# A change to a kernel

A Trainium2 kernel in raw Bass. Each change is traced through the code before it is run; then its result is given, and at the end why.

## The inputs

From the reference program:

~~~python
kernel_name = 'mk_xattn_ffn_d2_seqx_r8_4cc5ed'
~~~

The reference program's inputs, by name, type and shape:

~~~text
x: float32 [32, 128, 128]
ctx_1024: float32 [32, 128, 128]
mask_BxSxS2_ik1: int32 [32, 128, 128]
L0_xattn_Wq: float32 [128, 128]
L0_xattn_Wk: float32 [128, 128]
L0_xattn_Wv: float32 [128, 128]
L0_xattn_Wo: float32 [128, 128]
L0_ffn_W1: float32 [512, 128]
L0_ffn_b1: float32 [512]
L0_ffn_W2: float32 [128, 512]
L0_ffn_b2: float32 [128]
L1_xattn_Wq: float32 [128, 128]
L1_xattn_bq: float32 [128]
L1_xattn_Wk: float32 [32, 128]
L1_xattn_bk: float32 [32]
L1_xattn_Wv: float32 [32, 128]
L1_xattn_bv: float32 [32]
L1_xattn_Wo: float32 [128, 128]
L1_xattn_bo: float32 [128]
L1_xattn_ln_g: float32 [128]
L1_xattn_ln_b: float32 [128]
L1_ffn_wg_red: float32 [16, 128]
L1_ffn_wg: float32 [8, 16]
L1_ffn_w1: float32 [8, 128, 512]
L1_ffn_b1: float32 [8, 512]
L1_ffn_w2: float32 [8, 512, 128]
L1_ffn_b2: float32 [8, 128]
~~~

## The kernel

This version passes the check below. Parts that the changes do not touch are left out, as marked.

~~~python
from contextlib import ExitStack
from functools import partial
import numpy as np
import concourse.bass as bass
from concourse import mybir
ALU = mybir.AluOpType
ACT = mybir.ActivationFunctionType
AX = mybir.AxisListType
F32 = mybir.dt.float32
BF16 = mybir.dt.bfloat16
F16 = mybir.dt.float16
I32 = mybir.dt.int32
B, S, D = 32, 128, 128
HEADS, DK = 16, 8
# ... lines 15 to 22 left out
BODY = 6
AHEAD = 8
START = -4
EARLY = 8
NB = (B - AHEAD) // BODY
# ... lines 28 to 38 left out
GROUPS = ((0, 2), (2, 8), (8, 16), (16, 20), (20, 24), (24, 28), (28, 32))
# ... lines 40 to 52 left out
def build(nc, a, out):
    ctx = ExitStack()
    with ctx:
# ... lines 56 to 58 left out
        def sem(name):
            if name not in sems:
                sems[name] = ctx.enter_context(nc.semaphore(name))
            return sems[name]
# ... lines 63 to 70 left out
        XNT, VAL = bank[5][:, 0:PAIR], bank[5][:, PAIR:2 * PAIR]
# ... lines 72 to 115 left out
        mask = sb("mask", [128, BODY, 128], BF16)
        swapped = sb("swapped", [128, BODY, 128], BF16)
# ... lines 118 to 133 left out
        Vc = sb("Vc", [128, BODY, HEADS * VCOL])
# ... lines 135 to 143 left out
        omv = sb("omv", [128, BODY, 2])
        orstd = sb("orstd", [128, BODY])
# ... lines 146 to 165 left out
        wgs = sb("wgs", [EXPERTS, 2, GATE])
        mstats = sb("mstats", [128, B, 6])
        mmv = sb("mmv", [128, B, 2])
        mrstd = sb("mrstd", [128, B])
        mshift = sb("mshift", [128, B])
        spent = P32[:, 0:2, :].rearrange("p c n -> p (c n)")
        past = spent[0:1, 0:2 * BLOCKS * EXPERTS].rearrange("p (i n e) -> p i n e", i=2, e=EXPERTS)
        lg = sb("lg", [128, TURNS, 2, EXPERTS])
        ex = sb("ex", [128, TURNS, 2, EXPERTS])
        cand = sb("cand", [128, 2, EXPERTS])
        product = sb("product", [128, 2, EXPERTS])
        chosen = sb("chosen", [128, TURNS, 2, EXPERTS], F16)
        both = sb("both", [128, EXPERTS], F16)
        sums = sb("sums", [128, TURNS, EXPERTS], F16)
        regions = sb("regions", [128, EXPERTS])
        top = sb("top", [128, 3, B])
        sloti = sb("sloti", [128, B], I32)
        first = sb("first", [128, 3, EXPERTS + 1])
        blank = sb("blank", [128, EXPERTS, RW])
        zero = blank[:, 0, 0:2 * D]
        nothing = blank[:, 0, 0:PAIR // 2].bitcast(BF16)
        blk = sb("blk", [1, BLOCKS])
        steps = sb("steps", [1, EXPERTS])
        place = sb("place", [1, 3, BLOCKS])
        base = sb("base", [1, BLOCKS], I32)
        ends = sb("ends", [1, EXPERTS], I32)
        expert = sb("expert", [1, BLOCKS], I32)
        before = sb("before", [128, 128], F16)
        onesh = sb("onesh", [128, 128], F16)
        rows_d = nc.dram_tensor("expert_rows", [(EXPERTS + 1) * REGION, RW], F32, kind="Internal").ap()
        xd = a["x"].rearrange("b s d -> s b d")
        maskd = a["mask"].rearrange("b q k -> q b k")
        ctxd = a["ctxT"]
        first_loads = [
            (eye[:], a["eye"]), (W0[:], a["W0"].rearrange("n e m -> e n m")), (cosT[:], a["cosT"]), (sinT[:], a["sinT"]),
            (eyeb[:], a["eyeb"]),
        ]
        other_loads = [
            (wgr[:], a["wg"]), (negI[:], a["negI"]), (upper[:], a["upper"]),
            (W1Q[:], a["W1Q"]), (W1K[:], a["W1K"]), (W1V[:], a["W1V"]),
            (W1X[:, EXPERTS:], a["W1O"]), (W1OT[:], a["W1OT"]), (cols[:, 0:5], a["cols"]),
            (rowsb[:, 0, 0:32], a["bv"].partition_broadcast(128)),
            (rowsb[:, 1, :], a["bo"].partition_broadcast(128)),
            (rowsb[:, 2, :], a["b2"].partition_broadcast(128)),
            (F1b[:], a["F1b"]), (WGR[:], a["WGR"]), (rank[:], a["rank"].partition_broadcast(128)),
            (before[:], a["before"]), (blk[:], a["blk"].rearrange("(o n) -> o n", o=1)),
        ]
        late_loads = [(F1[:], a["F1"]), (F2[:], a["F2"].rearrange("(c p) n -> p c n", p=128))]
        expert_loads = [
            (M1b[:], a["M1b"]),
            (M2b[:].rearrange("p e n -> p (e n)"), a["M2b"].rearrange("e n -> (e n)").partition_broadcast(96)),
# ... lines 217 to 223 stand in the diff
        def p_slot(L, k, half):
            return (2 * (L * B + k % BODY) + half) % SLOTS_OF_P
        def both_pieces(b, s):
            q, k = QSLOT[s], 3 + KSLOT[s]
            return pieces[b][:, q:k + 1:k - q, :]
        body = {}
        def run(step, t):
            body["i"] = t // BODY
            step(t, t % BODY)
        def run_early(step, p):
            if isinstance(p, int) and p >= PAIRS - EARLY:
                run(step, p - (PAIRS - EARLY) - AHEAD)
        def body_loop(eng, step, first=-AHEAD, before=None, end=B + 3, nb=NB):
            for t in range(first, BODY):
                if before and t in before:
                    before[t]()
                run(step, t)
            with eng.Fori(1, nb) as i:
                body["i"] = i
                for j in range(BODY):
                    step(i * BODY + j, j)
            for t in range(nb * BODY, end):
                if before and t in before:
                    before[t]()
                run(step, t)
        def body_steps(step, first, end, before=None):
            for t in range(first, end):
                if before and t in before:
                    before[t]()
                run(step, t)
        def every_pair(step):
            for p in range(PAIRS):
                step(p, p % 2)
        def pair_loop(eng, step):
            for p in range(2):
                step(p, p)
            with eng.Fori(1, (PAIRS - EARLY) // 2) as i:
                for b in range(2):
                    step(i * 2 + b, b)
            for p in range(PAIRS - EARLY, PAIRS):
                step(p, p % 2)
        def is_batch(t):
            return not isinstance(t, int) or 0 <= t < B
        def is_pair(p):
            return not isinstance(p, int) or 0 <= p < PAIRS
        def pair(k):
            return body["i"] * (BODY // 2) + k // 2
        def turn(k):
            return k // 2 % 3
        def turns(k):
            return body["i"] + k // BODY + 1
        def block_loop(eng, step, first, end):
# ... lines 276 to 283 left out
            for j in range(BLOCKS - TURNS, end):
# ... lines 285 to 287 left out
        def _(sp):
            def load_x_chunk(c):
                w = B // X_CHUNKS
                sp.dma_start(X[:, c * w:(c + 1) * w, :], xd[:, c * w:(c + 1) * w, :]).then_inc(sem(f"x_loaded{c}"), 16)
            load_x_chunk(0)
            for dst, src in first_loads:
                sp.dma_start(dst, src).then_inc(sem("first_loaded"), 16)
            def attention(L):
# ... lines 296 to 312 left out
                    read = 4 * P0 if L and isinstance(p, int) and p < 3 else known(4 * (p + P0 - 2))
                    sp.wait_ge(sem("scoresT_ready"), count(read))
                def blank_max(k):
                    p, b = pair(k), turn(k)
                    if is_pair(p):
                        stack_free(p)
                        sp.dma_start(rows_of(Qs[b], MAXROW), nothing).then_inc(sem(f"stacked{L}{b}"), 16)
                def stack_first(k):
                    p, b = pair(k), turn(k)
                    if is_pair(p):
                        high, middle = known(p + P0 + 1), known(3 * (p + P0) + 1)
                        sp.wait_ge(sem("q_high"), high)
                        sp.wait_ge(sem("k_high"), high)
                        sp.wait_ge(sem("q_pieces"), middle)
                        for s in FIRST_SLOTS:
                            sp.dma_start(rows_of(stack[b], s), both_pieces(b, s)).then_inc(sem(f"stacked{L}{b}"), 16)
                def stack_last(k):
                    p, b = pair(k), turn(k)
                    if is_pair(p):
                        middle, low = known(3 * (p + P0) + 1), known(3 * (p + P0) + 3)
                        sp.wait_ge(sem("k_pieces"), middle)
                        for s in LAST_SLOTS:
                            if s == LAST_SLOTS[2]:
                                sp.wait_ge(sem("q_pieces"), low)
                                sp.wait_ge(sem("k_pieces"), low)
                            sp.dma_start(rows_of(stack[b], s), both_pieces(b, s)).then_inc(sem(f"stacked{L}{b}"), 16)
                def swap_mask(k):
                    p, b = pair(k), turn(k)
                    if is_pair(p):
                        slots = slice(k % BODY, k % BODY + 2)
                        sp.wait_ge(sem("mask_made"), known(p + 1))
                        for lo, hi in ((0, TILE), (TILE, 0)):
                            sp.dma_start(swapped[lo:lo + TILE, slots, :], mask[hi:hi + TILE, slots, :]
                                         ).then_inc(sem(f"mask_swapped{b}"), 16)
                def max_rows(t, k):
                    if is_batch(t):
                        sp.wait_ge(sem("negmaxT_ready"), t + T0 + 1)
                        sp.dma_start(rows_of(Qs[turn(k)], MAXROW)[:, :, k % 2 * S:(k % 2 + 1) * S],
                                     negpT[k % 2][:]).then_inc(sem(f"max_rows{L}{k % 2}"), 16)
                def step(t, j):
                    if j % 2 == 0:
                        blank_max(j + 4)
                        stack_first(j + 4)
                    else:
                        stack_last(j + 3)
                    max_rows(t + 1, j + 1)
                    if j % 2 == 1:
                        load_ctx(j + 7)
                        if L:
                            load_adj(j + 5)
                    if L and j % 2 == 0:
# ... lines 364 to 380 stand in the diff
            sp.dma_start(rows_d[0:DUMMIES * 128, 0:2 * D].rearrange("(n p) w -> p n w", p=128),
                         zero.unsqueeze(1).broadcast_to([128, DUMMIES, 2 * D])).then_inc(sem("rows_blank"), 16)
            sp.dma_start(rows_d[0:DUMMIES * 128, 2 * D:RW], a["tails"][0:DUMMIES * 128]).then_inc(sem("rows_blank"), 16)
            sp.dma_start(blank[:, :, 2 * D:RW], a["tails"][DUMMIES * 128:].rearrange("(e p) w -> p e w", p=128)
                         ).then_inc(sem("tails_loaded"), 16)
            body_loop(sp, attention(1))
            sp.wait_ge(sem("tails_loaded"), 16)
            sp.wait_ge(sem("ends_ready"), 1)
            for e in range(EXPERTS // 2):
                row = sp.value_load(ends[0:1, e:e + 1], min_val=0, max_val=(EXPERTS + 1) * REGION - 128)
                sp.dma_start(rows_d[bass.ds(row, 128), :], blank[:, e, :]).then_inc(sem("rows_blank"), 16)
            def first_row(j):
                return sp.value_load(base[0:1, bass.ds(j, 1)], min_val=0, max_val=(EXPERTS + 1) * REGION - 128)
            def load_xn(j, r, row):
                sp.wait_ge(sem("b_transposed"), count(j - TURNS + 1))
                sp.dma_start(XA[r], rows_d[bass.ds(row, 128), 0:D]).then_inc(sem(f"xa_loaded{r}"), 16)
            def load_x(j, r, row):
                sp.wait_ge(sem("b_y_ready"), count(j - TURNS + 1))
                sp.dma_start(XB[r], rows_d[bass.ds(row, 128), D:RW]).then_inc(sem(f"xb_loaded{r}"), 16)
            sp.wait_ge(sem("expert_ready"), 1)
            rows = {r: first_row(r) for r in range(TURNS)}
            sp.wait_ge(sem("rows_blank"), 16 * (2 + EXPERTS))
            sp.wait_ge(sem("scattered"), 16 * B)
            assert BLOCKS // TURNS % 2 == 1 and BLOCKS % TURNS == 0
            def step(j, r, turn):
                if body["entered"]:
                    rows[(r + 1) % TURNS], rows[(r + 2) % TURNS] = first_row(j + 1), first_row(j + 2)
                    body["entered"] = False
                if not isinstance(j, int) or j + TURNS < BLOCKS:
                    if not isinstance(j, int) or j >= 0:
                        rows[r] = first_row(j + TURNS)
                    load_xn(j + TURNS, r, rows[r])
                if not isinstance(j, int) or 0 <= j + 1 < BLOCKS:
                    load_x(j + 1, (r + 1) % TURNS, rows[(r + 1) % TURNS])
            block_loop(sp, step, -TURNS, BLOCKS)
        @block.tensor
        def _(pe):
            pe.wait_ge(sem("first_loaded"), FIRST_LOADED)
            def quantize_sums():
                pe.wait_ge(sem("weights_loaded"), LOADED)
                pe.wait_ge(sem("abs_summed"), 2)
                nc.tensor.matmul(SUMS, ones[:], qred[:], start=True, stop=True).then_inc(sem("abs_total"), 1)
            def attention(L, folds={}):
                T0, P0 = L * B, L * PAIRS
                n_kv = (HEADS, KV1)[L]
                m = n_kv * DK
                NORM = (2, 4)[L]
                WQ, WK, WV, WO = ((W0[:, 0, :], W0[:, 2, :], W0[:, 4, :], W0[:, 5, :]) if L == 0 else
                                  (W1Q[:], W1K[:], W1V[:], W1X[:]))
                def xn_transposes(k):
# ... lines 431 to 495 left out
                def masks_of_scores(k):
                    for r in range(2):
                        for c in range(2):
                            rows_ = (swapped, mask)[c == r][halves(r), k % BODY, :]
# ... lines 500 to 502 left out
                def masks_of_scoresT(k):
                    for c in range(2):
                        for r in range(2):
                            at = r ^ c
                            rows_ = (mask, swapped)[c][halves(r), k % BODY, :]
# ... lines 508 to 558 left out
                def pv(t, half, k):
# ... lines 560 to 566 left out
                    for r in range(2):
                        c = half * 2 + r
                        for i in range(HQ):
                            at = (packed_head(c, i) if L == 0 else c) * VCOL - r * HALF
                            mm = nc.tensor.matmul(PVOUT[VCOL * i:VCOL * (i + 1), half * 128:(half + 1) * 128],
                                                  Vc[:, k % BODY, at:at + VCOL],
# ... lines 573 to 754 left out
            for t in range(-AHEAD, START):
# ... lines 756 to 761 left out
            body_loop(pe, step, START, {B + 1: first_products})
            rest()
            body_loop(pe, early, EARLY - AHEAD, {B + 4: counts}, LAST)
            experts()
        @block.scalar
        def _(act):
            act.wait_ge(sem("ones_set"), 1)
            nc.scalar.activation(warm[:], ones[:, 0:1], ACT.Exp).then_inc(sem("warm"), 1)
            def attention(L):
# ... lines 771 to 792 left out
                def values(k):
                    p = pair(k)
                    if is_pair(p):
                        n_kv = (HEADS, KV1)[L]
                        src = VAL.rearrange("p (b n) -> p b n", b=2)[:, :, 0:n_kv * DK]
                        j = k % BODY
                        act.wait_ge(sem("v_projected"), p + P0 + 1)
                        act.wait_ge(sem("pv_done"), count(4 * (p + P0) - 8))
                        nc.scalar.copy(Vc[:, j:j + 2, 0:n_kv * VCOL].rearrange("p b (h e) -> p b h e", e=VCOL)[:, :, :, 0:DK],
                                       src.rearrange("p b (h d) -> p b h d", d=DK)).then_inc(sem("v_ready"), 1)
# ... lines 803 to 825 left out
                def normalise(k, tiles):
                    p = pair(k)
                    if is_pair(p):
                        if L == 0:
                            group = next(g for g, (_, end) in enumerate(GROUPS) if 2 * p < end) if isinstance(p, int) else len(GROUPS) - 1
# ... lines 831 to 886 left out
            def ffn(early):
# ... lines 888 to 903 left out
                def first_evacs():
                    act.wait_ge(sem("weights_loaded"), LOADED)
# ... lines 906 to 926 left out
            for t in range(-AHEAD, START):
# ... lines 928 to 933 left out
            body_loop(act, step, START, {B + 1: first_evacs}, nb=NB - 1)
            rest()
            body_loop(act, early, EARLY - AHEAD, None, LAST, nb=NB - 1)
# ... lines 937 to 943 left out
        def _(pool):
# ... lines 945 to 972 left out
            def x_group(g):
                lo, end = GROUPS[g]
                pool.wait_ge(sem("x0_stats"), 2 * end)
                x_shift("shifted0", slice(lo, end), end - lo, g)
            def attention(L):
# ... lines 978 to 999 left out
                    if is_batch(t):
                        nm = negmax[:, k % 2]
                        pool.wait_ge(sem("maxima"), 2 * (t + T0) + 2)
                        pool.wait_ge(sem("negmax_transposed"), count(t + T0))
                        nc.gpsimd.tensor_tensor(negp[:, :, 0, :], nm, zero[:, 0:HEADS].rearrange("p (r h) -> p r h", r=2), ALU.add).then_inc(sem("negmax_split"), 1)
                        pool.wait_ge(sem("negmax_split"), 4 * (t + T0) + 1)
                        nc.gpsimd.tensor_tensor(negrest[:], nm, negp[:, :, 0, :], ALU.subtract).then_inc(sem("negmax_split"), 1)
                        nc.gpsimd.tensor_tensor(negp[:, :, 1, :], nm, negp[:, :, 0, :], ALU.subtract).then_inc(sem("negmax_split"), 1)
                        pool.wait_ge(sem("negmax_split"), 4 * (t + T0) + 3)
                        nc.gpsimd.tensor_tensor(negp[:, :, 2, :], negrest[:], negp[:, :, 1, :], ALU.subtract).then_inc(sem("negmax_split"), 1)
                def out_rstd(u):
                    if is_pair(u):
                        tiles = slice(2 * u % BODY, 2 * u % BODY + 2)
                        pool.wait_ge(sem("out_norm1"), 8 * u + 8)
                        pool.wait_ge(sem("attn_added"), count(2 * u + 2 + B - BODY))
                        nc.gpsimd.tensor_tensor(orstd[:, tiles], omv[:, tiles, 1], powers[:, 5:7], ALU.add).then_inc(sem("out_rstd"), 1)
                        pool.wait_ge(sem("out_rstd"), 2 * u + 1)
                        nc.gpsimd.tensor_tensor(orstd[:, tiles], orstd[:, tiles], powers[:, 0:2], ALU.pow).then_inc(sem("out_rstd"), 1)
                def add_bias(k):
                    p = pair(k)
                    if is_pair(p):
                        pool.wait_ge(sem("xn_ready"), 2 * (p + P0) + 2)
                        pool.wait_ge(sem("base_read"), p + 1)
                        x = LX[:, 2 * p:2 * p + 2, :]
                        nc.gpsimd.tensor_tensor(x, x, bias1[:].unsqueeze(1).broadcast_to([128, 2, EXPERTS + 128]), ALU.add
                                                ).then_inc(sem("x_biased"), 1)
                def mean_rstd(u):
                    if is_pair(u):
                        tiles = slice(2 * u, 2 * u + 2)
                        rs = mrstd[:, tiles]
                        pool.wait_ge(sem("m_aggregated"), 2 * u + 2)
                        nc.gpsimd.tensor_tensor(rs, mmv[:, tiles, 1], powers[:, 5:7], ALU.add).then_inc(sem("m_rstd"), 1)
                        pool.wait_ge(sem("m_rstd"), 2 * u + 1)
                        nc.gpsimd.tensor_tensor(rs, rs, powers[:, 0:2], ALU.pow).then_inc(sem("m_rstd"), 1)
                def scattered_at(t):
                    return {B: (), B + 1: (26, 27), B + 2: (), B + 3: (28, 29), B + 4: (30, 31), B + 5: ()}.get(t, (t - 8,))
                def scatter(t):
                    if is_batch(t):
                        pool.wait_ge(sem("slots_ready"), t // 2 + 1)
                        pool.wait_ge(sem("scored"), t // 2 + 1)
                        pool.wait_ge(sem("m_normal"), 2 * (t // 2) + 2)
                        nc.gpsimd.indirect_dma_start(out=rows_d, out_offset=bass.IndirectOffsetOnAxis(ap=sloti[:, t:t + 1], axis=0),
                                                     in_=XR[:, t, :], in_offset=None).then_inc(sem("scattered"), 16)
                def step(t, j):
                    split_max(t + 1, j + 1)
                    k, which = (j + 4, 1) if j % 2 == 0 else (j + 5, 0)
                    if L and j % 2 == 1:
                        out_rstd((t - 3) // 2)
                    cut(k, which)
                    if L == 0:
                        if j % 2 == 0:
# ... lines 1051 to 1058 stand in the diff
                            scatter(25)
                        if j % 2 == 0:
                            add_bias(j + 4)
                        else:
                            mean_rstd((t - 5) // 2)
                        for i in scattered_at(t):
                            scatter(i)
                return step
            step = attention(0)
            for i in range(2):
                nc.gpsimd.memset(stack[i][:].bitcast(F32)[:, :, 0, :], 0.0).then_inc(sem("stacks_cleared"), 1)
            x_group(0)
            x_group(1)
            for t in range(-AHEAD, START):
                run(step, t)
            early = attention(1)
            def ffn_rstd(p, b):
                if is_pair(p):
                    rstd_of("f_xn_ready", p, 2, fmv[:, b], frstd[:, b], 2)
            def ffn_bias(p):
                if is_pair(p):
                    pool.wait_ge(sem("f_xn_ready"), 2 * p + 2)
                    x = X[:, 2 * p:2 * p + 2, :] if isinstance(p, int) else X[:, bass.ds(p * 2, 2), :]
                    nc.gpsimd.tensor_tensor(x, x, rowsb[:, 2:3, :].broadcast_to([128, 2, 128]), ALU.add).then_inc(sem("f_biased"), 1)
            def ffn_step(p, b):
                ffn_rstd(p + 4, b)
                ffn_bias(p + 2)
                run_early(early, p)
                if b == 1:
                    pool.wait_ge(sem("x1_stats"), 4 * p + 4)
                    x_shift("shifted1", slice(2 * p - 2, 2 * p + 2), 4, p // 2)
                    x_deviation(slice(2 * p - 2, 2 * p + 2), p // 2)
            def gate_norm():
                pool.wait_ge(sem("gate_unit"), 2)
                nc.gpsimd.tensor_tensor(wgn[:, 1:2], wgn[:, 0:1], powers[0:EXPERTS, 4:5], ALU.pow).then_inc(sem("gate_norm"), 1)
            body_loop(pool, step, START, {-2: partial(x_group, 2),
                                          B - 7: gate_norm,
                                          B - 1: partial(ffn_rstd, 0, 0), B: partial(ffn_rstd, 1, 1),
                                          B + 1: partial(ffn_rstd, 2, 0), B + 2: partial(ffn_rstd, 3, 1)})
            pool.wait_ge(sem("weights_loaded"), LOADED)
            pool.wait_ge(sem("ln_folded"), 3)
            ffn_bias(0)
            ffn_bias(1)
            every_pair(ffn_step)
            pool.wait_ge(sem("tokens_numbered"), 1)
            body_steps(early, EARLY - AHEAD, LAST)
            def step(j, r, turn):
                pool.wait_ge(sem("b_y_ready"), count(j + 1))
                pool.sem_inc(sem("going_out"), 1)
                at_ = by[r].bitcast(I32)[:, D:D + 1]
                nc.gpsimd.indirect_dma_start(out=out, out_offset=bass.IndirectOffsetOnAxis(ap=at_, axis=0),
# ... lines 1110 to 1114 left out
        def _(dve):
# ... lines 1116 to 1126 left out
            def norm_stats(name, index, n, src, st_, mv_):
                for i in range(n):
                    nc.vector.bn_stats(st_[:, i, :], src(i)).then_inc(sem(name + "_stats"), 1)
# ... lines 1130 to 1133 left out
            def norm_apply(name, index, n, src, mv_, rs_, dst):
                dve.wait_ge(sem(name + "_rstd"), count(2 * (index + 1)))
                for i in range(n):
                    nc.vector.tensor_scalar(dst(i), src(i), mv_[:, i, 0:1], rs_[:, i:i + 1], ALU.subtract, ALU.mult
                                            ).then_inc(sem(name), 1)
            def attention(L, folds={}):
# ... lines 1140 to 1146 left out
                def rotate(k, which):
# ... lines 1148 to 1155 left out
                    for tab, dst, off in ((cosT, rotA, 0), (sinT, rotB, PAIR)):
                        ins = nc.vector.tensor_tensor(
                            dst[which][:].rearrange("p (b s) -> p b s", b=2),
# ... lines 1159 to 1172 left out
                def values(k):
                    p, j = pair(k), k % BODY
                    if is_pair(p):
# ... lines 1176 to 1180 left out
                        src = VAL.rearrange("p (b n) -> p b n", b=2)[:, :, 0:m].rearrange("p b (h d) -> p b h d", d=DK)
                        nc.vector.tensor_tensor(v, src, bias, ALU.add).then_inc(sem("v_ready"), 1)
                def make_mask(k):
# ... lines 1184 to 1188 left out
                    for i in range(2):
                        ins = nc.vector.scalar_tensor_tensor(mask[:, (k + i) % BODY, :], adj[turn(k)][:, i, :], 0.0, upper[:],
# ... lines 1191 to 1210 left out
                def out_stats(t, k):
                    if is_batch(t):
                        dve.wait_ge(sem(f"out_norm{L}"), NORM * t + 2)
                        dve.wait_ge(sem("out_rstd"), count(2 * (t // 2) - BODY + 2))
# ... lines 1215 to 1217 left out
                        nc.vector.bn_aggr(omv[:, k % BODY, :], ostat[:]).then_inc(sem(f"out_norm{L}"), 1)
                def pair_of(t, k):
                    return t // 2 if isinstance(t, int) else pair(k)
                def add_out(t, k):
                    if is_batch(t):
# ... lines 1223 to 1226 left out
                        else:
# ... lines 1228 to 1233 left out
                            nc.vector.scalar_tensor_tensor(LX[:, t, :], OUTX, orstd[:, k % BODY:k % BODY + 1], LX[:, t, :], ALU.mult, ALU.add
# ... lines 1235 to 1245 left out
                    if is_batch(t):
                        dve.wait_ge(sem("attn_added"), t + T0 + 1)
                        nc.vector.bn_stats(mstats[:, t, :], X[:, t, :]).then_inc(sem("m_stats"), 1)
                per = [128, 2, EXPERTS]
                ranked = rank[:].unsqueeze(1).broadcast_to(per)
                def choose(u):
                    if not is_pair(u):
                        return
                    tiles, r = slice(2 * u, 2 * u + 2), u % TURNS
                    dve.wait_ge(sem("attn_added"), 2 * u + 2 + T0)
                    nc.vector.tensor_reduce(top[:, 0, tiles], LOGITS[:, tiles, :], AX.X, ALU.max, negate=True).then_inc(sem("topped"), 1)
                    dve.wait_ge(sem("m_stats"), 2 * u + 2)
                    nc.vector.bn_aggr(mmv[:, 2 * u, :], mstats[:, 2 * u, :]).then_inc(sem("m_aggregated"), 1)
                    dve.wait_ge(sem("topped"), 3 * u + 1)
                    nc.vector.tensor_tensor(lg[:, r], LOGITS[:, tiles, :], top[:, 0, tiles].unsqueeze(2).broadcast_to(per), ALU.add
                                            ).then_inc(sem("logits_centred"), 1)
                    nc.vector.bn_aggr(mmv[:, 2 * u + 1, :], mstats[:, 2 * u + 1, :]).then_inc(sem("m_aggregated"), 1)
                    dve.wait_ge(sem("logits_centred"), u + 1)
                    nc.vector.scalar_tensor_tensor(cand[:], lg[:, r], 0.0, ranked, ALU.is_ge, ALU.mult).then_inc(sem("topped"), 1)
                    dve.wait_ge(sem("topped"), 3 * u + 2)
                    nc.vector.tensor_reduce(top[:, 1, tiles], cand[:], AX.X, ALU.max).then_inc(sem("topped"), 1)
                    dve.wait_ge(sem("topped"), 3 * u + 3)
                    nc.vector.tensor_tensor(chosen[:, r], ranked, top[:, 1, tiles].unsqueeze(2).broadcast_to(per), ALU.is_equal
                                            ).then_inc(sem("chosen_ready"), 1)
                def carry(u):
                    if not is_pair(u):
                        return
                    r = u % TURNS
                    dve.wait_ge(sem("chosen_ready"), u + 1)
                    nc.vector.tensor_tensor(both[:], chosen[:, r, 0, :], chosen[:, r, 1, :], ALU.add).then_inc(sem("summed"), 1)
                    dve.wait_ge(sem("summed"), 2 * u + 1)
                    nc.vector.tensor_tensor(sums[:, (u + 1) % TURNS, :], sums[:, r, :], both[:], ALU.add).then_inc(sem("summed"), 1)
                def mean_shift(u):
                    if is_pair(u):
                        tiles = slice(2 * u, 2 * u + 2)
                        dve.wait_ge(sem("m_rstd"), 2 * u + 2)
                        nc.vector.scalar_tensor_tensor(mshift[:, tiles], mmv[:, tiles, 0], -1.0, mrstd[:, tiles], ALU.mult, ALU.mult
                                                       ).then_inc(sem("m_shifted"), 1)
                def place_of(u):
                    if is_pair(u):
                        dve.wait_ge(sem("ranked"), u + 1)
                        nc.vector.tensor_tensor(product[:], RANKS.rearrange("p (t e) -> p t e", e=EXPERTS), chosen[:, u % TURNS],
                                                ALU.mult).then_inc(sem("ranks_read"), 1)
                        dve.wait_ge(sem("ranks_read"), u + 1)
                        with nc.allow_low_precision("row numbers are exact"):
                            nc.vector.tensor_reduce(sloti[:, 2 * u:2 * u + 2], product[:], AX.X, ALU.add).then_inc(sem("slots_ready"), 1)
                def score(u):
                    if is_pair(u):
                        tiles = slice(2 * u, 2 * u + 2)
                        dve.wait_ge(sem("gate_exp"), 2 * u + 2)
                        nc.vector.tensor_reduce(top[:, 2, tiles], ex[:, u % TURNS], AX.X, ALU.add).then_inc(sem("gate_summed"), 1)
# ... lines 1297 to 1304 stand in the diff
                    else:
                        rotate(j + 5, 1)
                    maxima(t + 2, 1, j + 2)
                    denominators(t - 1)
                    norm_out(t - 1)
                    if isinstance(t, int) and t in folds:
                        dve.wait_ge(sem("out_projected"), t - 1)
                        folds[t]()
                    add_out(t - 2, j - 2)
                def step1(t, j):
                    if j % 2 == 1:
                        values(j + 3)
                        if t > B:
                            score((t - 7) // 2)
                    else:
                        place_of((t - 6) // 2)
                    maxima(t + 2, 0, j + 2)
                    add_out(t - 3, j - 3)
                    if j % 2 == 0:
                        base_values(j + 6)
                        make_mask(j + 4)
                        mean_shift((t - 6) // 2)
                    else:
                        choose((t - 5) // 2)
                    maxima(t + 2, 1, j + 2)
                    denominators(t - 1)
                    norm_out(t - 1)
                    out_stats(t - 1, j - 1)
                    tile_stats(t - 3)
                    if j % 2 == 1:
                        carry((t - 5) // 2)
                        if t < B:
                            score((t - 7) // 2)
                step = (step0, step1)[L]
                return step
            def ffn(early, biases):
                def x_of(p):
                    if isinstance(p, int):
                        return lambda i: X[:, 2 * p + i, :]
                    return lambda i: X[:, bass.ds(p * 2 + i, 1), :].rearrange("p o d -> p (o d)")
                def stats_of(p, b):
                    if is_pair(p):
                        norm_stats("f_xn_ready", p, 2, x_of(p), fstats[:, b], fmv[:, b])
                def normalise(p, b):
                    if is_pair(p):
                        dve.wait_ge(sem("f_transposed"), count(p - 1))
                        norm_apply("f_xn_ready", p, 2, x_of(p), fmv[:, b], frstd[:, b], lambda i: fxn[:, b, i, :])
                def add(p):
                    dve.wait_ge(sem("f_biased"), p + 1)
                    for h in range(2):
                        dve.wait_ge(sem("f_down"), 2 * p + h + 1)
# ... lines 1356 to 1407 left out
                nc.vector.tensor_reduce(place[:, 0, :], past[:, 0], AX.X, ALU.add).then_inc(sem("placing"), 1)
                dve.wait_ge(sem("placing"), 8)
                nc.vector.tensor_scalar(expert[:], place[:, 0, :], float(EXPERTS - 1), None, ALU.min).then_inc(sem("placing"), 1)
                nc.vector.tensor_tensor(steps[:], first[0:1, 2, 1:EXPERTS + 1], first[0:1, 2, 0:EXPERTS], ALU.subtract).then_inc(sem("placing"), 1)
                dve.wait_ge(sem("placing"), 10)
                nc.vector.tensor_tensor(past[:, 1], past[:, 0], steps[:].unsqueeze(1).broadcast_to(over), ALU.mult).then_inc(sem("placing"), 1)
                dve.wait_ge(sem("placing"), 11)
                nc.vector.tensor_reduce(place[:, 1, :], past[:, 1], AX.X, ALU.add).then_inc(sem("placing"), 1)
                dve.wait_ge(sem("placing"), 12)
                nc.vector.scalar_tensor_tensor(place[:, 2, :], blk[:], 128.0, place[:, 1, :], ALU.mult, ALU.add).then_inc(sem("placing"), 1)
                dve.wait_ge(sem("placing"), 13)
                nc.vector.tensor_scalar(base[:], place[:, 2, :], float(EXPERTS * REGION), None, ALU.add).then_inc(sem("expert_ready"), 1)
            def bias_ones():
                nc.vector.memset(thrice[:], 0.0).then_inc(sem("bias_cut"), 1)
                dve.wait_ge(sem("bias_cut"), 1)
                for k in range(3):
                    nc.vector.memset(thrice[32 * k:32 * k + 1, :], 1.0).then_inc(sem("bias_cut"), 1)
            def bias_first():
                dve.wait_ge(sem("experts_loaded"), EXPERTS_LOADED)
                nc.vector.tensor_copy(bpieces[:], M2b[:]).then_inc(sem("bias_cut"), 1)
            def bias_rest():
                dve.wait_ge(sem("bias_cut"), 5)
                nc.vector.tensor_tensor(M2b[:], M2b[:], bpieces[:], ALU.subtract).then_inc(sem("bias_cut"), 1)
            def bias_second():
                dve.wait_ge(sem("bias_cut"), 6)
                nc.vector.tensor_copy(bpieces[32:64], M2b[32:64]).then_inc(sem("bias_cut"), 1)
            def bias_again():
                nc.vector.tensor_copy(bpieces[64:96], M2b[64:96]).then_inc(sem("bias_cut"), 1)
            def bias_last():
                dve.wait_ge(sem("bias_cut"), 8)
                nc.vector.tensor_tensor(M2b[64:96], M2b[64:96], bpieces[64:96], ALU.subtract).then_inc(sem("bias_cut"), 1)
            def bias_third():
                dve.wait_ge(sem("bias_cut"), 9)
                nc.vector.tensor_copy(bpieces[64:96], M2b[64:96]).then_inc(sem("biases_cut"), 1)
            def experts():
                def step(j, r, turn):
                    n2 = (r + 2) % TURNS
                    if not isinstance(j, int) or 0 <= j + 2 < BLOCKS:
                        e = dve.value_load(expert[0:1, bass.ds(j + 2, 1)], min_val=0, max_val=EXPERTS - 1)
                        nc.vector.tensor_copy(b1e[n2], M1b[:, bass.ds(e, 1), :].rearrange("p o c -> p (o c)")).then_inc(sem("b_bias"), 1)
                        nc.vector.tensor_copy(W1e[n2], M1[:, bass.ds(e, 1), :].rearrange("p o n -> p (o n)")).then_inc(sem("b_picked"), 1)
                    if not isinstance(j, int) or 0 <= j < BLOCKS:
                        dve.wait_ge(sem(f"xb_loaded{r}"), 16 * turn)
                        dve.wait_ge(sem(f"gone_out{r}"), count(16 * (turn - 1)))
                        nc.vector.tensor_copy(by[r].bitcast(I32)[:, D:D + 1], XB[r].bitcast(I32)[:, TOKEN_AT - D:TOKEN_AT - D + 1]
                                              ).then_inc(sem("b_numbered"), 1)
                        dve.wait_ge(sem("b_down"), count(j + 1))
                        nc.vector.scalar_tensor_tensor(by[r][:, 0:D], bank[4 + r][:, 0:D], XB[r][:, SCORE_AT - D:SCORE_AT - D + 1],
                                                       XB[r][:, 0:D], ALU.mult, ALU.add).then_inc(sem("b_y_ready"), 1)
                dve.wait_ge(sem("expert_ready"), 1)
                dve.wait_ge(sem("experts_loaded"), EXPERTS_LOADED)
# ... lines 1459 to 1465 stand in the diff
                for t in range(lo, end):
                    nc.vector.bn_aggr(xmv[:, t, :], xst[:, t, :]).then_inc(sem("x0_stats"), 1)
            step = attention(0, {B - 8: lambda: mean_abs(), B - 7: lambda: gate_unit(), B - 6: lambda: gate_turned(),
                                 B - 5: lambda: gate_plain(), B - 4: lambda: gate_centred(), B - 3: lambda: scale_norm(),
                                 B - 2: lambda: fold_bias(), B - 1: lambda: fold_norm()})
            def clear(i):
                nc.vector.memset(stack[i][:].bitcast(F32)[:, :, 1, :], ONES).then_inc(sem("stacks_cleared"), 1)
            x_group(0)
            x_group(1)
            for i in range(3):
                clear(i)
            dve.wait_ge(sem("first_loaded"), FIRST_LOADED)
            for t in range(-AHEAD, START):
                run(step, t)
            dve.wait_ge(sem("zeros_set"), 1)
            FW = (F1[:], F2[:].rearrange("p c n -> p (c n)"))
            def sum_weights():
                dve.wait_ge(sem("weights_loaded"), LOADED)
                for i, w in enumerate(FW):
                    nc.vector.tensor_reduce(qred[:, i:i + 1], w, AX.X, ALU.add, apply_absolute_value=True).then_inc(sem("abs_summed"), 1)
            def mean_abs():
                dve.wait_ge(sem("abs_total"), 1)
                nc.vector.tensor_scalar(qgam[:], SUMS, 1.0 / (FF * D), 1e-5, ALU.mult, ALU.add).then_inc(sem("mean_abs"), 1)
                dve.wait_ge(sem("mean_abs"), 1)
                nc.vector.reciprocal(qred[:], qgam[:]).then_inc(sem("mean_abs"), 1)
            def quantize(i):
                w = FW[i]
                dve.wait_ge(sem("mean_abs"), 2)
                nc.vector.tensor_scalar(w, w, qred[:, i:i + 1], 1.0, ALU.mult, ALU.min).then_inc(sem(f"quant{i}"), 1)
                dve.wait_ge(sem(f"quant{i}"), 1)
                nc.vector.tensor_scalar(w, w, -1.0, BIG_ROUND, ALU.max, ALU.add).then_inc(sem(f"quant{i}"), 1)
                dve.wait_ge(sem(f"quant{i}"), 2)
                nc.vector.tensor_scalar(w, w, BIG_ROUND, None, ALU.subtract).then_inc(sem("quantized"), 1)
            def gate_square():
                sum_weights()
                nc.vector.tensor_tensor(wgs[:, 0, :], wgr[:], wgr[:], ALU.mult).then_inc(sem("gate_unit"), 1)
                dve.wait_ge(sem("gate_unit"), 1)
                nc.vector.tensor_reduce(wgn[:, 0:1], wgs[:, 0, :], AX.X, ALU.add).then_inc(sem("gate_unit"), 1)
            def gate_unit():
                dve.wait_ge(sem("gate_unit"), 2)
                dve.wait_ge(sem("gate_norm"), 1)
                nc.vector.tensor_scalar(wgn[:, 2:3], wgn[:, 1:2], 1e-4, None, ALU.max).then_inc(sem("gate_unit"), 1)
                dve.wait_ge(sem("gate_unit"), 3)
                nc.vector.reciprocal(wgn[:, 0:1], wgn[:, 2:3]).then_inc(sem("gate_unit"), 1)
                dve.wait_ge(sem("gate_unit"), 4)
                nc.vector.tensor_scalar(wgs[:, 1, :], wgr[:], wgn[:, 0:1], None, ALU.mult).then_inc(sem("gate_unit"), 1)
                quantize(0)
            def gate_turned():
                dve.wait_ge(sem("gate_T"), 1)
                nc.vector.tensor_copy(wgT[:], FOLD[0:GATE, 0:EXPERTS]).then_inc(sem("gate_unitT"), 1)
                quantize(1)
# ... lines 1517 to 1544 left out
            body_loop(dve, step, START, {-3: partial(x_group, 2), B - 8: gate_square, B - 2: partial(begin, 0),
                                         B - 1: partial(begin, 1), B: partial(begin, 2), B + 1: regions_set})
# ... lines 1547 to 1623 left out
~~~

## The check

Each version is built for the chip and then run in the instruction-level simulator with its race detector on. The run must end, and the outputs must be finite and agree with the reference within bounds. A version can fail by a data race, a semaphore race, a deadlock, NaN or inf, wrong values, a read of memory that it has not written, or a refusal by the build. The simulator fills memory that was never written with NaN and refuses most reads of bytes that still belong to an earlier tile.

## Change 1, to the kernel above

~~~diff
--- before.py
+++ after.py
@@ -217,7 +217,7 @@
             (M1[:], a["M1"].rearrange("e p n -> p e n")),
             (M2[:], a["M2"].rearrange("e (c p) n -> p e c n", p=128)),
         ]
-        X_CHUNKS = 4
+        X_CHUNKS = 8
         FIRST_LOADED, LOADED, EXPERTS_LOADED = 16 * len(first_loads), 16 * (len(other_loads) + len(late_loads)), 16 * len(expert_loads)
         def rows_of(tile, s):
             return tile[s:s + 15 * STRIDE + 1:STRIDE]
@@ -364,17 +364,20 @@
                         swap_mask(j + 4)
                 return step
             step = attention(0)
+            load_x_chunk(1)
             for t in range(-AHEAD, START):
                 run(step, t)
-            load_x_chunk(1)
+            load_x_chunk(2)
+            load_x_chunk(3)
             for dst, src in other_loads:
                 sp.dma_start(dst, src).then_inc(sem("weights_loaded"), 16)
-            def load_late():
-                for dst, src in late_loads:
-                    sp.dma_start(dst, src).then_inc(sem("weights_loaded"), 16)
+            def load_late(i):
+                dst, src = late_loads[i]
+                sp.dma_start(dst, src).then_inc(sem("weights_loaded"), 16)
             sp.wait_ge(sem("stacks_cleared"), 6)
             sp.wait_ge(sem("zeros_set"), 1)
-            body_loop(sp, step, START, {-2: partial(load_x_chunk, 2), 1: partial(load_x_chunk, 3), 3: load_late})
+            body_loop(sp, step, START, {-1: partial(load_x_chunk, 4), 1: partial(load_x_chunk, 5), 3: partial(load_x_chunk, 6),
+                                       5: partial(load_x_chunk, 7), NB * BODY: partial(load_late, 0), NB * BODY + 1: partial(load_late, 1)})
             for dst, src in expert_loads:
                 sp.dma_start(dst, src).then_inc(sem("experts_loaded"), 16)
             sp.wait_ge(sem("zeros_set"), 1)
@@ -1051,8 +1054,8 @@
                             whole(j + 6, 0)
                         else:
                             whole(j + 5, 1)
-                        if isinstance(t, int) and 1 <= t <= 4:
-                            x_group(2 + t)
+                        if isinstance(t, int) and 3 <= t <= 6:
+                            x_group(t)
                     if L:
                         if t == B:
                             scatter(24)
@@ -1297,8 +1300,8 @@
                         dve.wait_ge(sem("gate_summed"), u + 1)
                         nc.vector.reciprocal(XR[:, tiles, SCORE_AT], top[:, 2, tiles]).then_inc(sem("scored"), 1)
                 def step0(t, j):
-                    if isinstance(t, int) and 0 <= t <= 3:
-                        x_group(3 + t)
+                    if isinstance(t, int) and 2 <= t <= 5:
+                        x_group(1 + t)
                     maxima(t + 2, 0, j + 2)
                     if j % 2 == 0:
                         rotate(j + 6, 0)
@@ -1459,7 +1462,9 @@
                 block_loop(dve, step, -2, BLOCKS)
             def x_group(g):
                 lo, end = GROUPS[g]
-                dve.wait_ge(sem(f"x_loaded{lo // (B // X_CHUNKS)}"), 16)
+                w = B // X_CHUNKS
+                for c in range(lo // w, (end - 1) // w + 1):
+                    dve.wait_ge(sem(f"x_loaded{c}"), 16)
                 for t in range(lo, end):
                     nc.vector.bn_stats(xst[:, t, :], X[:, t, :]).then_inc(sem("x0_stats"), 1)
                 dve.wait_ge(sem("x0_stats"), lo + end)
~~~

### Trace

1. The diff, hunk by hunk.
 - `X_CHUNKS` goes from 4 to 8, so w = 4 tiles per chunk, with semaphores `x_loaded0` to `x_loaded7`.
 - SP issues chunk 1 before its t = -8 step and chunks 2 and 3 after the t = -5 step. Chunks 4 to 7 come at t = -1, 1, 3, 5. `load_late` becomes one load per call, at `NB * BODY` and `NB * BODY + 1`, on `weights_loaded`.
 - Pool, L = 0: `x_group(2 + t)` for t 1..4 becomes `x_group(t)` for t 3..6 (`x0_stats`, `shifted0`).
 - DVE `step0`: `x_group(3 + t)` for t 0..3 becomes `x_group(1 + t)` for t 2..5.
 - DVE `x_group` waits on each chunk that its group covers.

2. Chunk coverage. `load_x_chunk(c)` moves tiles 4c to 4c+3. GROUPS gives (0,2), (2,8), (8,16), (16,20), (20,24), (24,28), (28,32). `range(lo // w, (end - 1) // w + 1)` gives: group 0, chunk 0; group 1, chunks 0 and 1; group 2, chunks 2 and 3; groups 3 to 6, chunks 4, 5, 6, 7 in turn. Each chunk has its own semaphore with one DMA of 16, so a wait for 16 means the whole chunk has landed, as the Trainium skill's DMA page says of a full count. All eight chunks are issued exactly once. The loads are covered.

3. When SP issues the chunks. `body_loop` from START = -4 runs t = -4..5 in Python, then Fori(1, 4), then t = 24..34. Keys -1, 1, 3, 5 lie in the first range, and 24 and 25 in the tail, so all six calls are emitted. Chunk 1 goes out before SP's early steps, and chunks 2 and 3 before `sp.wait_ge(sem("stacks_cleared"), 6)`. DVE's `x_group(0)` and `x_group(1)` come before its `clear(i)`; they need chunks 0 and 1 only, both issued ahead of SP's steps. No cycle at this point.

4. DVE group timing. `{-3: partial(x_group, 2)}` is unchanged. `2 <= t <= 5` gives t = 2, 3, 4, 5 → groups 3, 4, 5, 6. All four values are Python ints in the first range of -4..5. Each group adds n bn_stats and n bn_aggr, so `x0_stats` reaches 2 * end: 40, 48, 56, 64. The inner wait `lo + end` for group 3 is 36: 32 from tiles 0..15 plus 4 new ones. It matches. DVE runs all seven groups.

5. Pool group timing. The test is `isinstance(t, int) and 3 <= t <= 6`. Does Pool have an int t of 6? Its calls are `run(step, t)` for t = -8..-5, then `body_loop(pool, step, START, {...})` with nb = NB = (32 - 8) // 6 = 4. The first Python loop is `for t in range(first, BODY)`, that is -4..5. The next t, 6, is `step(i * BODY + j, j)` inside `with eng.Fori(1, nb) as i`. There i is the loop's runtime value, which is why the code elsewhere chooses `X[:, bass.ds(p * 2, 2), :]` when p is not an int. So at 6 `isinstance(t, int)` is false. The next int is 24, outside the range.

6. Consequently Pool emits group 3 at t = 3, group 4 at t = 4 and group 5 at t = 5, and never group 6. Could another call supply it? The printed calls are `x_group(0)`, `x_group(1)` and `partial(x_group, 2)` at -2; none names 6. In the old code t = 1..4 gave groups 3..6, all within the unrolled steps, so group 6 was emitted then. The `x_shift("shifted0", slice(28, 32), 4, 6)` call is lost from the program.

7. Who needs group 6? ACT's `normalise` has `group = next(g for ... if 2 * p < end) if isinstance(p, int) else len(GROUPS) - 1`. Inside ACT's Fori, p comes from `pair(k)` with the symbolic `body["i"]`, so group = 6. The first Fori step on ACT therefore asks for the last group, whatever pair it handles. The wait itself is in the left-out lines 831 on; the group number computed just ahead serves to set how far `shifted0` must have come. With group 6 never produced, a wait for that count can never be met.

8. What follows the stall. ACT stops in its first loop trip (t from 6). The layer-0 normalised tiles for the pairs of that trip are not made, PE lacks their transposes and projections, DVE's `rotate` and `maxima` wait on PE, Pool's `split_max` on `maxima`, and SP's `stack_first` on `q_high`. None of these leads back to a Pool instruction that would run group 6, because no such instruction exists. All queues come to rest on waits.

9. Could the loss show first as something else? Without such a wait, ACT would read the shift and rstd of tiles 28..31 where none was written, which would give NaN or a read of unwritten memory. That point is reached only near t = 20 or later in the stream, so a wait in the first loop trip would stop the run earlier.

10. Late loads. DVE's `gate_square` at B - 8 = 24 calls `sum_weights`, which waits for `LOADED`; SP issues late load 0 before its step 24 and load 1 after it. SP's step 24 waits for `negmaxT_ready` at 26, batch 25. DVE's `maxima(t + 2, ...)` for batch 25 run at t = 23, and Pool's `split_max(25)` comes first in its step 24, so neither needs DVE's step 24. PE's order around `quantize_sums` is left out, so a second cycle there is not decided. It lies after the stall of step 7 in any case.

11. Weighing. The chunk split and DVE's new waits hold. The certain fault on every schedule is Pool's range ending at 6 where the unrolled steps end at 5: group 6's `shifted0` is never incremented, while ACT's loop body selects group 6. The forecast is a hang beginning in ACT's first Fori trip. Unwritten or NaN statistics would be the lesser alternative if the hidden wait took another form.

Verdict before the run: it deadlocks (chance of passing: 3 in 100).

### Result

The version deadlocked.

~~~text
DeadlockException: Deadlock detected!
simulate(): machine quiescent with 7 timeline(s) still parked — deadlock:
  The program has branches, so an instruction said to be still to come may never run.
  Core 0: ACT is stuck at I-6490 (RegisterAlu, just before kernel.py:841): shifted0 (Sem216) is 12 and must be >= 14. Everything found on this core that adds to it has run; PL I-8797 (TensorTensor, kernel.py:972) is the last in program order.
  Core 0: SP is stuck at I-224 (DMACopy, kernel.py:350): negmaxT_ready (Sem120) is 8 and must be >= 9. ACT I-6459 (TensorCopy, kernel.py:823) adds 1 on each pass of its loop, and ACT is stuck in that loop at I-6490; 44 more instructions would add to it.
  Core 0: PL is stuck at I-8872 (TensorTensor, kernel.py:998): q_high (Sem113) is 6 and must be >= 7. ACT I-6517 (TensorCopy, kernel.py:795) would add 1, but comes 5 instructions after I-6490, where ACT is stuck; 19 more instructions would add to it.
  Core 0: DVE is stuck at I-10499 (EventSemaphore, just before kernel.py:1200): scores_ready (Sem166) is 19 and must be >= 20. PE I-1765 (Matmult, kernel.py:532) adds 1 on each pass of its loop, and PE is stuck in that loop at I-1947; 63 more instructions would add to it.
  Core 0: PE is stuck at I-1947 (EventSemaphore, just before kernel.py:441): xn_ready (Sem157) is 15 and must be >= 16. ACT I-6510 (Activation, kernel.py:841) would add 1, but comes 3 instructions after I-6490, where ACT is stuck; 36 more instructions would add to it.
~~~

## Trying a fix

Steps 5 to 7 found this fault: `shifted0` rests at 12, two for each of Pool's six groups, while ACT's loop asks for 14. Group 6 must be produced inside the unrolled steps. Starting Pool's range one step earlier, matching DVE's mapping, restores it.

~~~diff
--- before.py
+++ after.py
@@ -1055,6 +1055,6 @@
                         else:
                             whole(j + 5, 1)
-                        if isinstance(t, int) and 3 <= t <= 6:
-                            x_group(t)
+                        if isinstance(t, int) and 2 <= t <= 5:
+                            x_group(1 + t)
                     if L:
                         if t == B:
~~~

Pool emits groups 3 to 6 at steps 2 to 5, so `shifted0` reaches 14. DVE computes each group's statistics at the start of the same-numbered step, and SP issues chunk 7 before its step 5, so no early cycle appears. The remaining risk is the late loads: SP sends the second after step 24, and PE's wait for `LOADED`, whose place in PE's order is left out, may precede the transpose that step needs. Passing looks more likely than not. Chance of passing: 75 in 100.

The patched version passed the check.

The run confirms that Pool's four groups now fall within its unrolled steps, and that the late loads close no cycle, the doubt that step 10 and the forecast left over left-out PE lines; the patched version was not run on a chip. The patch cures the fault. It gives up Pool's lag of one step behind DVE for groups 3 to 6. Keeping the range at 3 to 5 and adding group 6 at t = 5 would likely do too, and keep the lag for groups 3 to 5; it was not run.

## Why change 1 failed

Rule, from the code and the message: a wait cannot be met if the program, with the passes of its loops counted, performs too few increments of its semaphore. Before the change, `1 <= t <= 4` with `x_group(2 + t)` kept all four groups inside Pool's unrolled steps, where t is a Python int. A chip would hang too: the increment is absent from the instruction stream.

The trace in hindsight. The trace's forecast of a deadlock was right, and steps 5 to 7 decided it.

Step 8 is false in two places. "SP's `stack_first` on `q_high`": SP is parked at `negmaxT_ready`, 8 against 9, which is the `max_rows` wait. "Pool's `split_max` on `maxima`": Pool is parked at `q_high`, 6 against 7.

Step 7 rested on a left-out wait; the message confirms it with 14. Its "first Fori step" is likely, as `negmaxT_ready` stands at 8. Step 9's "near t = 20 or later" was a guess and was not run. Step 10's doubt about the late loads is settled by the patched version, which keeps them where the change put them and passes.

To carry over. When a guard like `isinstance(t, int) and lo <= t <= hi` is shifted, check that each value whose call is needed is still an unrolled step of that engine's loop, and count the increments that will run against the largest wait, here the one that symbolic trips use.
